# A change to a kernel

A Trainium2 kernel in raw Bass. Each change is traced through the code before it is run; then its result is given, and at the end why.

## The inputs

The reference program's inputs, by name, type and shape:

~~~text
x: float32 [32, 128, 128]
ctx_1024: float32 [32, 128, 128]
L0_attn_wq: float32 [16, 128, 8]
L0_attn_bq: float32 [16, 1, 8]
L0_attn_wk: float32 [16, 128, 8]
L0_attn_bk: float32 [16, 1, 8]
L0_attn_wv: float32 [16, 128, 8]
L0_attn_bv: float32 [16, 1, 8]
L0_attn_wo: float32 [128, 128]
L0_attn_bo: float32 [128]
L0_xattn_Wk: float32 [8, 8]
L0_xattn_Wq: float32 [8, 8]
L0_xattn_Wv: float32 [8, 8]
L0_xattn_Wo: float32 [128, 128]
L0_ffn_W1: float32 [512, 128]
L0_ffn_b1: float32 [512]
L0_ffn_W2: float32 [128, 512]
L0_ffn_b2: float32 [128]
~~~

## The kernel

This version passes the check below. Parts that the changes do not touch are left out, as marked.

~~~python
import struct
from contextlib import ExitStack
import concourse.bass as bass
from concourse import mybir
F32 = mybir.dt.float32
F16 = mybir.dt.float16
BF16 = mybir.dt.bfloat16
I16 = mybir.dt.int16
ALU = mybir.AluOpType
ACT = mybir.ActivationFunctionType
AXX = mybir.AxisListType.X
AX2 = mybir.AxisListType.XY
RMAX = bass.bass_isa.ReduceOp.max
B, S, D, H, E = 32, 128, 128, 16, 8
FF = 512
HALVES = 2
HH = H // HALVES
HQ = 4
PAIR = 2 * S
PAIRS = B // 2
SCALE = float(E) ** -0.5
EPS = 1e-5
NTERM = 3
GROUPS = 4
GROUPS_HALF = GROUPS // HALVES
GROUP_ROWS = 32
MAX_AT = GROUP_ROWS - 1
ROW_STEP = 4
MROW = 256.0
MROW_PAIR = struct.unpack("<f", struct.pack("<HH", 0x5C00, 0x5C00))[0]
Q_PARTS = (0, 0, 1)
K_PARTS = (0, 1, 0)
MAGIC = 12582912.0
NAMES = ("sq", "sk", "cq", "ck")
NHC = FF // 128
CH = 1024
NCH = B * S // CH
NU = NCH * NHC
NG = B // 4
RNG, TOP, SC, INV, ZR, ZU, ZP, LO, HI, OUT, ROUT, EOUT = range(12)
INT_TOP = 32000.0
PIECES = [(0, CH // 2), (CH // 2, CH // 2)] + [(c * CH, CH) for c in range(1, NCH)]
NP = len(PIECES)
INVERSE_AT, X_SCALES, H_SCALES = 5, 12, 17
DVE_PIECES = 3
DVE_ALONE = (1, 3, 5, 7)
MAKERS = ([u for u in range(NU) if u not in DVE_ALONE], list(DVE_ALONE))
INT_ORDER = [u for c in range(NCH) for u in sorted(range(c * NHC, (c + 1) * NHC), key=lambda u: u not in DVE_ALONE)]
LEAD_PAIRS = 6
ORDER = [("S", i) for i in range(LEAD_PAIRS)]
for _i in range(PAIRS - LEAD_PAIRS):
    ORDER += [("C", _i), ("S", LEAD_PAIRS + _i)]
ORDER += [("C", _i) for _i in range(PAIRS - LEAD_PAIRS, PAIRS)]
RING = 4
LOADS = 2
TASKS = 2 * B
FIRST_SLOT, LAST_SLOT = -5, TASKS + 3
QK_AT, V_AT, CK_AT, FILL_AT, VC_AT, BIAS_AT = 5, 4, 5, 4, 3, -1
XT_AT, XN_AT, CT_AT, CN_AT = 8, 3, 9, 6
Q_AT = 6
XT_LATER_AT, CQ_AT, X1_TURNED = 11, 8, 8
CROSS_RING_AT = (1, 3, 5, 11)
LEAD_SLOTS = 2
EXT_AT = [(4 * i, 4) for i in range(B // 4 - 1)] + [(B - 4, 2), (B - 2, 2)]
NEXT = len(EXT_AT)
EXT_SLOTS = {TASKS - 2: (0, 1), TASKS - 1: (2, 3), TASKS: (4, 5), TASKS + 1: (6,), TASKS + 2: (7,)}
class Task:
    def __init__(self, kind, m, pos):
        self.kind, self.m, self.pos = kind, m, pos
        self.pair, self.half = divmod(m, 2)
        self.ring = self.pair % RING
        self.par, self.place = pos % 2, pos % 4
    @property
    def q(self):
        return "sq" if self.kind == "S" else "cq"
    @property
    def k(self):
        return "sk" if self.kind == "S" else "ck"
SEQ = [Task(kind, 2 * i + half, 2 * at + half) for at, (kind, i) in enumerate(ORDER) for half in range(2)]
S_POS = {t.m: t.pos for t in SEQ if t.kind == "S"}
C_POS = {t.m: t.pos for t in SEQ if t.kind == "C"}
S_FIRST = {S_POS[2 * i]: i for i in range(PAIRS)}
C_FIRST = {C_POS[2 * i]: i for i in range(PAIRS)}
def task(k):
    return SEQ[k] if 0 <= k < TASKS else None
LATE_STATS = TASKS - 2
def late_stats(k):
    return task(k - 4) if k <= LATE_STATS else None
def outputs(k):
    if k <= LATE_STATS:
        places = [k - 5]
    elif k == LATE_STATS + 1:
        places = [k - 5, k - 4]
    else:
        places = [k - 4]
    return [task(p) for p in places if task(p) is not None]
def tasks_to(k):
    return min(max(k + 1, 0), TASKS)
def s_to(k):
    return sum(p <= k for p in S_POS.values())
def k_pair(k):
    return S_FIRST.get(k + QK_AT)
def q_pair(k):
    i = S_FIRST.get(k + Q_AT)
    if i is not None and i >= LEAD_PAIRS:
        return i
    i = S_FIRST.get(k + QK_AT)
    return i if i is not None and i < LEAD_PAIRS else None
def xT_pairs(k):
    ahead = [(i, XT_AT if i < LEAD_PAIRS else XT_LATER_AT) for i in range(LOADS, PAIRS)]
    return [i for i, at in ahead if S_POS[2 * i] - at == k]
def cq_pairs(k):
    free = [C_POS[2 * (i - 2)] - FILL_AT + 1 if i > 1 else FIRST_SLOT for i in range(PAIRS)]
    return [i for i in range(PAIRS) if max(C_POS[2 * i] - CQ_AT, S_POS[2 * i] + X1_TURNED, free[i]) == k]
def projections_at(k):
    found = (q_pair(k), k_pair(k), S_FIRST.get(k + V_AT), C_FIRST.get(k + CK_AT))
    return next((i for i in found if i is not None), None)
def over_slots(slot):
    for k in range(FIRST_SLOT, LAST_SLOT + 1):
        slot(k)
def decoder_layer(nc, xT, xN, cT, cN, wq, wk, wv, bq, bk, bv, woT_u, bo, Wk, Wq, Wv, woT_x,
                  w1T, b1, w2T, b2, out):
    with ExitStack() as ctx:
        def sb(name, shape, dt=F32):
            return ctx.enter_context(nc.sbuf_tensor(name, shape, dt))
        def sem(name):
            return ctx.enter_context(nc.semaphore(name))
# ... lines 128 to 141 left out
        minus_half = sb("minus_half", [128, 1])
        w1_sb, w2_sb = sb("w1_sb", [128, FF]), sb("w2_sb", [128, FF])
        w1_q, w2_q = sb("w1_q", [128, FF], BF16), sb("w2_q", [128, FF], BF16)
# ... lines 145 to 165 left out
        def v_aug(kind, ring, half):
            at = (2 * ring + half) * v_tile
            return v_words[kind][:, at:at + v_tile].rearrange("p (h c) -> p h c", h=H)
        def v_places(words_, i, first, count):
            return words_.rearrange("p (b i j c) -> p b i j c", i=2, j=4, c=32)[:, :, i, :, first:first + count]
        def v_pair(kind, ring):
            return v_words[kind][:, 2 * ring * v_tile:2 * (ring + 1) * v_tile]
# ... lines 173 to 182 left out
        x2_all = sb("x2_all", [128, B, D])
        x2_ext = sb("x2_ext", [128, 2, NEXT])
        hT = arena_h[:, :].rearrange("p (c t) -> p c t", c=NHC)
        hq = arena_q[:, :].bitcast(BF16).rearrange("p (c t) -> p c t", c=NHC)
        xqT = sb("xqT", [128, B * S], BF16)
        x_word = [sb(f"x_word{i}", [128, CH], I16) for i in range(2)]
        x_int = [sb(f"x_int{i}", [128, CH], BF16) for i in range(2)]
        ext = [sb(f"ext{i}", [128, 2]) for i in range(2)]
        top, top_diag = [sb(f"top{i}", [2, 1]) for i in range(2)], [sb(f"top_diag{i}", [2, 2]) for i in range(2)]
        qs = [sb(f"quant{i}", [128, 12]) for i in range(2)]
        h_ext = sb("h_ext", [128, 2, NU + 1])
        y_out = [sb(f"y_out{i}", [128, 4, D]) for i in range(4)]
        o_stats, o_mv = sb("o_stats", [128, 8, 6]), [sb(f"o_mv{i}", [128, 4, 2]) for i in range(4)]
        o_root, minus_col = [sb(f"o_root{i}", [128, 4, 4]) for i in range(4)], sb("minus_col", [128, 1])
        ident_out = sb("ident_out", [128, 128])
        ps = ctx.enter_context(nc.psum_tensor("ps", [128, 8 * 512], F32))
        def bank(i, n=1):
            return ps[:, 512 * i:512 * (i + n)]
        ps_s1 = bank(0, 2)
        ps_s2 = bank(2, 2)
        ps_u = bank(4)
        ps_t = bank(5)
        ps_x = bank(6)
        ps_o = ps_t[:, 2 * S:3 * S]
        ps_p = bank(7)
        ps_ext = bank(7)
        w_q, w_k, w_v, w_b = sem("wq_landed"), sem("wk_landed"), sem("wv_landed"), sem("bq_bk_landed")
        w_out, w_cross, w_ffn = sem("w_out_landed"), sem("w_cross_landed"), sem("w_ffn_landed")
# ... lines 211 to 214 left out
        s_stacks = {kind: [sem(f"stacks_{name}{i}_landed") for i in range(RING)] for kind, name in (("S", "self"), ("C", "cross"))}
# ... lines 216 to 224 left out
        w_ready, w_step, dve_step = sem("w_abs_ready"), sem("w_quant_step"), sem("dve_step")
# ... lines 226 to 236 left out
        split_done = {n: sem(f"split_{n}") for n in NAMES}
        xb, vc, mm = sem("x_bias_done"), sem("v_ctx_done"), sem("min_max_done")
        f_ext, f_et, f_top, f_all = (sem("extremes_done"), sem("extremes_turned"), sem("extremes_diagonal"),
                                     sem("extremes_shared"))
        w_magic, w_ints = sem("w_magic_done"), sem("w_ints_done")
        w_turned, w_diag, w_shared = sem("w_abs_turned"), sem("w_abs_diagonal"), sem("w_abs_shared")
        f_xm, f_xi, f_xt, f_xo = (sem("x_words_done"), sem("x_int_done"), sem("x_int_turned"), sem("xqT_done"))
        f_h, f_g, f_mx = sem("ffn1_done"), sem("gelu_done"), sem("h_extreme_done")
        f_hm, f_hd, f_hi = sem("h_words_act"), sem("h_words_dve"), sem("h_int_done")
        f_out, f_zr, f_ru = sem("out_scale_done"), sem("zero_point_done"), sem("out_root_unit_done")
        f_lh, q_step, f_xp = sem("h_bounds_done"), sem("pool_scale_step"), sem("x_int_pool_done")
        f_b, f_id, f_y = sem("x2_bias_done"), sem("ident_out_done"), sem("ffn2_done")
        f_bs, f_ag, f_ve, f_rx, f_sh = (sem("o_stats_done"), sem("o_mean_var_done"), sem("o_var_eps_done"),
                                        sem("o_root_done"), sem("o_shift_done"))
        f_za, f_zd = sem("o_normalised_act"), sem("o_normalised_dve")
        block = ctx.enter_context(nc.Block())
        def made_before(u):
            return MAKERS[u in DVE_ALONE].index(u)
        def h_words(u, first=0, count=CH):
            j = made_before(u)
            if j < 2:
                place = xqT[:, (2 * (u in DVE_ALONE) + j) * CH:][:, 0:CH].bitcast(I16)
            else:
                c, hc = divmod(MAKERS[u in DVE_ALONE][j - 2], NHC)
                place = hT[:, hc, c * CH:(c + 1) * CH].bitcast(I16)[:, 0:CH]
            return place[:, first:first + count]
        def low_words(tile):
            return tile.bitcast(mybir.dt.int16).rearrange("p (t w) -> p t w", w=2)[:, :, 0]
        def out_order(tile):
            return tile.rearrange("p (h e) -> p e h", h=H)
        def by_group(tile):
            return tile.rearrange("p (e g a) -> p g e a", g=GROUPS, a=HQ)
        def in_groups(tile):
            return tile.rearrange("p (g e a) -> p g e a", g=GROUPS, a=HQ)
        def need(eng, semaphore, count):
            if count > 0:
                eng.wait_ge(semaphore, count)
        def landed(i, ring, each=16):
            return (i // ring + 1) * each
        def stacks_landed(name, i):
            return s_stacks["S" if name[0] == "s" else "C"][i % RING], landed(i, RING, 2 * 16 * NTERM)
        def split(eng, name, full, i):
            hi, lo = parts[name][i % 2][:, 0, :], parts[name][i % 2][:, 1, :]
            if i > 1:
                eng.wait_ge(*stacks_landed(name, i - 2))
            eng.tensor_tensor(hi, full, zero_col[:, 0:1].broadcast_to([128, PAIR]), ALU.add).then_inc(split_hi[name], 1)
            eng.wait_ge(split_hi[name], i + 1)
            eng.tensor_tensor(lo, full, hi, ALU.subtract).then_inc(split_done[name], 1)
        @block.sync
        def _(sp):
            def load_xT(i):
                if i >= LOADS:
                    sp.wait_ge(pvv, i - LOADS + 1)
                sp.dma_start(xT_in[i % LOADS][:, :], xT[:, i * PAIR:(i + 1) * PAIR]).then_inc(s_xT[i % LOADS], 16)
            def load_xN(i):
                if i >= RING:
                    sp.wait_ge(xb, i - RING + 1)
                sp.dma_start(xN_in[i % RING][:, :, :],
                             xN[2 * i:2 * i + 2].rearrange("b s d -> s b d")).then_inc(s_xN[i % RING], 16)
            def load_cT(i):
                if i >= LOADS:
                    sp.wait_ge(pck, i - LOADS + 1)
                sp.dma_start(cT_in[i % LOADS][:, :], cT[:, i * PAIR:(i + 1) * PAIR]).then_inc(s_cT[i % LOADS], 16)
            def load_cN(i):
                if i >= LOADS:
                    sp.wait_ge(vc, i - LOADS + 1)
                sp.dma_start(cN_in[i % LOADS][:, :, :],
                             cN[2 * i:2 * i + 2].rearrange("b s d -> s b d")).then_inc(s_cN[i % LOADS], 16)
            def fill(name, which, i):
                sp.wait_ge(split_done[name], i + 1)
                for t, part in enumerate(which):
                    sp.dma_start(stack[name][i % RING][t::ROW_STEP, :, :],
                                 parts[name][i % 2][:, part, :]).then_inc(stacks_landed(name, i)[0], 16)
            def ring_free(pos, i):
                if i >= RING:
                    sp.wait_ge(p2, 2 * pos[2 * (i - RING) + 1] + 2)
# ... lines 313 to 318 left out
            def setup_loads():
                for dst, src in ((bv_sb, bv), (wo_self, woT_u), (bo_wide, bo.partition_broadcast(128))):
                    sp.dma_start(dst[:, :], src).then_inc(w_out, 16)
                load_xN(0)
            def ffn_loads():
                sp.dma_start(w1_sb[:, :], w1T).then_inc(w_ffn, 16)
                sp.dma_start(w2_sb[:, :].rearrange("p (c n) -> p c n", c=NHC),
                             w2T.rearrange("(c p) n -> p c n", p=128)).then_inc(w_ffn, 16)
                sp.dma_start(b1_sb[:, :], b1).then_inc(w_ffn, 16)
                sp.dma_start(b2_wide[:, :], b2.partition_broadcast(128)).then_inc(w_ffn, 16)
# ... lines 329 to 359 left out
            for g in range(NG):
                if g < NG - 1:
                    sp.wait_ge(f_za, g + 1)
                else:
                    sp.wait_ge(f_zd, 1)
                sp.dma_start(out[4 * g:4 * g + 4].rearrange("b s d -> s b d"), y_out[g % 4][:, :, :]).then_inc(s_out[g % 4], 16)
            for i in range(4):
                sp.wait_ge(s_out[i], 16 * (NG // 4))
        @block.gpsimd
        def _(pool):
# ... lines 370 to 374 left out
            pool.memset(minus_col[:, :], -1.0)
            pool.memset(magic_col[:, :], MAGIC).then_inc(columns, 1)
            pool.memset(ident[:, :], 0.0)
            pool.memset(head_mask[:, :, :], 1.0).then_inc(mask_step, 1)
# ... lines 379 to 386 left out
            def v_ones(words_):
                for i in range(2):
                    last = pool.memset(v_places(words_, i, 16 * i + E, E), 1.0)
                last.then_inc(v_ready, 1)
            rest = v_words["S"][:, 2 * v_tile:]
# ... lines 392 to 395 left out
            def blocks():
# ... lines 397 to 407 left out
                pool.tensor_tensor(bv_wide[:, :], bv_sb[:, 0:1].broadcast_to([128, 128]),
                                   zero_col[:, 0:1].broadcast_to([128, 128]), ALU.add).then_inc(blks, 1)
            def cross_ring(r):
                pool.memset(v_pair("C", r), 0.0).then_inc(v_zeroed, 1)
                pool.memset(stack_words["ck"][r], MROW_PAIR)
                pool.memset(stack_words["cq"][r], 0.0).then_inc(c_cleared, 1)
                pool.wait_ge(v_zeroed, 2 + r)
                v_ones(v_pair("C", r))
            def slot(k):
                for v in outputs(k):
                    pool.wait_ge(ag, v.pos + 1)
                    pool.tensor_tensor(var_eps[v.par][:, :], mean_var[v.place][:, 1:2], eps_col[:, :], ALU.add).then_inc(ve, 1)
                    pool.wait_ge(ve, v.pos + 1)
                    need(pool, xn, v.pos - 3)
                    pool.tensor_tensor(rstd[v.place][:, :], var_eps[v.par][:, :], minus_half[:, :], ALU.pow).then_inc(rq, 1)
                i = S_FIRST.get(k + FILL_AT)
                if i:
# ... lines 425 to 430 left out
                if i is not None:
# ... lines 432 to 436 left out
                    pool.tensor_tensor(x_bias[i % RING][:, :, :], xN_in[i % RING][:, :, :],
                                       bias_self[:, :].unsqueeze(1).broadcast_to([128, 2, D]), ALU.add).then_inc(xb, 1)
                i = C_FIRST.get(k + VC_AT)
                if i is not None:
# ... lines 441 to 465 left out
            for i in range(DVE_PIECES, NP):
# ... lines 467 to 469 left out
                pool.tensor_scalar(x_int[i % 2][:, 0:n], x_word[i % 2][:, 0:n], qs[0][:, HI:HI + 1],
                                   qs[0][:, LO:LO + 1], ALU.min, ALU.max).then_inc(f_xp, 1)
            def x2_bias(c):
                t = x2_all[:, c * 8:(c + 1) * 8, :]
                pool.tensor_tensor(t, t, b2_wide[:, :].unsqueeze(1).broadcast_to([128, 8, D]),
                                   ALU.add).then_inc(f_b, 1)
            for c in range(NCH):
                pool.wait_ge(f_xi, DVE_PIECES)
                pool.wait_ge(f_xp, NP - DVE_PIECES)
                x2_bias(c)
            def out_scale():
                c = lambda n: qs[1][:, n:n + 1]
                pool.wait_ge(dve_step, X_SCALES + 3)
                pool.tensor_scalar(c(SC), c(RNG), 1e-8, None, ALU.max).then_inc(q_step, 1)
                pool.wait_ge(q_step, 1)
                pool.tensor_tensor(c(OUT), c(SC), w_scale[:, 1:2], ALU.mult).then_inc(f_out, 1)
                pool.wait_ge(f_zr, 1)
                pool.tensor_scalar(c(ZU), c(ZR), -MAGIC, -128.0, ALU.add, ALU.add).then_inc(q_step, 1)
                pool.wait_ge(q_step, 2)
                pool.tensor_scalar(c(ZP), c(ZU), -128.0, 127.0, ALU.max, ALU.min).then_inc(q_step, 1)
                pool.wait_ge(q_step, 3)
                pool.tensor_scalar(c(LO), c(ZP), -1.0, -128.0, ALU.mult, ALU.add)
                pool.tensor_scalar(c(HI), c(ZP), -1.0, 127.0, ALU.mult, ALU.add).then_inc(f_lh, 1)
                pool.wait_ge(f_ru, 1)
                pool.tensor_tensor(ident_out[:, :], ident[:, :], c(ROUT).broadcast_to([128, 128]), ALU.mult).then_inc(f_id, 1)
                pool.tensor_tensor(c(EOUT), c(ROUT), c(ROUT), ALU.mult).then_inc(q_step, 1)
                pool.wait_ge(q_step, 4)
                pool.tensor_tensor(c(EOUT), c(EOUT), eps_col[:, :], ALU.mult).then_inc(q_step, 1)
            out_scale()
            for g in range(NG):
                r = o_root[g % 4]
                mv = o_mv[g % 4]
                if g == 0:
                    pool.wait_ge(q_step, 5)
                pool.wait_ge(f_ag, 4 * (g + 1))
                if g >= 4:
                    pool.wait_ge(f_za, g - 3)
                pool.tensor_tensor(r[:, 0, :], mv[:, :, 1], qs[1][:, EOUT:EOUT + 1].broadcast_to([128, 4]), ALU.add).then_inc(f_ve, 1)
                pool.tensor_tensor(r[:, 3, :], mv[:, :, 0], minus_col[:, 0:1].broadcast_to([128, 4]), ALU.mult)
                pool.wait_ge(f_ve, g + 1)
                pool.tensor_tensor(r[:, 1, :], r[:, 0, :], minus_half[:, 0:1].broadcast_to([128, 4]), ALU.pow).then_inc(f_rx, 1)
                pool.wait_ge(f_rx, g + 1)
                pool.tensor_tensor(r[:, 2, :], r[:, 3, :], r[:, 1, :], ALU.mult).then_inc(f_sh, 1)
        @block.scalar
        def _(act):
# ... lines 515 to 518 left out
            for j, w in enumerate((Wk, Wq, Wv)):
                act.dma_start(small_w[:, j, :], w.unsqueeze(0).broadcast_to([H, E, E])).then_inc(w_cross, 16)
            def slot(k):
                a, z, w, v, nxt = task(k), task(k - 1), task(k - 2), task(k - 6), task(k + 1)
# ... lines 523 to 580 left out
                if k == 3:
                    act.wait_ge(w_step, 3)
                    for j, w in enumerate((w1_sb, w2_sb)):
                        act.activation(w[:, :], w[:, :], ACT.Identity, bias=magic_col[:, :],
                                       scale=w_inv[:, j:j + 1]).then_inc(w_magic, 1)
                if v is not None and v.kind == "S":
                    if w is None:
                        act.wait_ge(tx, v.m + 1)
                    need(act, split_done["cq"], v.pair - RING + 1)
                    act.copy(cq_full[v.ring][:, v.half * S:v.half * S + S], ps_x[:, 2 * S:3 * S]).then_inc(txe, 1)
            over_slots(slot)
            act.preload_act_table(ACT.Gelu)
            def x_to_words(i):
                at, n = PIECES[i]
                if i >= 2:
                    act.wait_ge(f_xi, i - 1)
                act.activation(x_word[i % 2][:, 0:n], x2_all[:, :, :].rearrange("p b d -> p (b d)")[:, at:at + n],
                               ACT.Copy, scale=qs[0][:, INV:INV + 1]).then_inc(f_xm, 1)
            def xqT_out(i):
                at, n = PIECES[i]
                act.wait_ge(f_xt, i + 1)
                act.copy(xqT[:, at:at + n], bank(i % 2).bitcast(BF16)[:, 0:n]).then_inc(f_xo, 1)
            def gelu(u, tok, src):
                c, hc = divmod(u, NHC)
                act.activation(hT[:, hc, tok], src, ACT.Gelu, bias=b1_sb[:, hc:hc + 1],
                               scale=qs[0][:, OUT:OUT + 1]).then_inc(f_g, 1)
            act.wait_ge(dve_step, INVERSE_AT)
            x_to_words(0)
            x_to_words(1)
            xqT_out(0)
            xqT_out(1)
            act.wait_ge(dve_step, X_SCALES)
            for i in range(2):
                act.wait_ge(f_h, i + 1)
                gelu(0, slice(i * 512, (i + 1) * 512), bank(2 + i))
            x_to_words(2)
            for u in range(1, NU):
                c, hc = divmod(u, NHC)
                act.wait_ge(f_h, u + 2)
                gelu(u, slice(c * CH, (c + 1) * CH), bank(2 + 2 * (u % 3), 2))
                if hc == 1 and c == 0:
                    x_to_words(3)
                if hc == 0 and 1 <= c < NCH - 2:
                    x_to_words(c + 3)
                if hc == 1 and c + 1 < NCH:
                    xqT_out(c + 2)
            act.preload_act_table_set("natural_log_exp_and_others")
            act.wait_ge(dve_step, X_SCALES + INVERSE_AT)
            def h_to_words(u):
                c, hc = divmod(u, NHC)
                h = hT[:, hc, c * CH:(c + 1) * CH]
                need(act, f_hm, made_before(u) - 1)
                act.activation(h_words(u), h, ACT.Copy, scale=qs[1][:, INV:INV + 1]).then_inc(f_hm, 1)
            def o_norm(g):
                r = o_root[g % 4]
                act.wait_ge(f_sh, g + 1)
                if g >= 4:
                    act.wait_ge(s_out[g % 4], 16 * (g // 4))
                for b in range(4):
                    last = act.activation(out_order(y_out[g % 4][:, b, :]),
                                          bank(g)[:, b * D:(b + 1) * D].rearrange("p (e h) -> p e h", h=H), ACT.Identity,
                                          bias=r[:, 2, b:b + 1], scale=r[:, 1, b:b + 1])
                last.then_inc(f_za, 1)
            for u in range(NU):
                if u not in DVE_ALONE:
# ... lines 646 to 649 left out
        def _(dve):
# ... lines 651 to 659 left out
            def pair_0():
                dve.wait_ge(b_turned, 1)
                dve.tensor_copy(bqk_sb[:, :], ps_t[:, 0:2]).then_inc(b_ready, 1)
                dve.wait_ge(columns, 1)
                for i, (name, full) in enumerate((("sq", q_full), ("sk", k_full))):
                    dve.wait_ge(eqk, i + 1)
                    split(dve, name, full[:, :], 0)
                dve.memset(stack_words["sk"][1], MROW_PAIR)
                dve.memset(stack_words["sq"][1], 0.0).then_inc(cleared, 1)
                dve.wait_ge(masks, 1)
                dve.tensor_copy(ident_b[:, :], ident[:, :])
            def folded_weights():
                dve.wait_ge(pe_setup, 1)
                dve.tensor_tensor(bias_self[:, :], ps_t[:, 0:D], bo_wide[:, :], ALU.add)
                dve.tensor_copy(g_cross[:, :], ps_t[:, D:2 * D])
                dve.tensor_copy(wo_cross[:, :], ps_t[:, 2 * D:3 * D]).then_inc(folded, 1)
            def weight_extremes():
                dve.wait_ge(w_ffn, 16 * 4)
                for j, w in enumerate((w1_sb, w2_sb)):
                    dve.tensor_reduce(w_abs[:, j:j + 1], w[:, :], AXX, ALU.max, apply_absolute_value=True).then_inc(w_ready, 1)
            quantised = [0]
            def own_step(ins):
                quantised[0] += 1
                ins.then_inc(w_step, 1)
                dve.wait_ge(w_step, quantised[0])
            def weight_top():
                dve.wait_ge(w_turned, 1)
                own_step(dve.tensor_reduce(w_top[:, :], ps_t[0:2, 2 * S:3 * S], AXX, ALU.max))
                dve.tensor_scalar(w_top_diag[:, :], ident[0:2, 0:2], w_top[:, 0:1], None, ALU.mult).then_inc(w_diag, 1)
            def weight_scale():
                dve.wait_ge(w_shared, 1)
                own_step(dve.tensor_scalar(w_scale[:, :], ps_t[:, 3 * S:3 * S + 2], 1.0 / 127.0, 1e-8, ALU.mult, ALU.max))
            def weight_ints():
                for j, (w, q) in enumerate(((w1_sb, w1_q), (w2_sb, w2_q))):
                    dve.wait_ge(w_magic, j + 1)
                    dve.tensor_scalar(q[:, :], low_words(w[:, :]), -127.0, 127.0, ALU.max, ALU.min).then_inc(w_ints, 1)
            def x2_extremes(i):
                first, count = EXT_AT[i]
                rows = x2_all[:, first:first + count, :]
                dve.wait_ge(xn, C_POS[first + count - 1] + 1)
                dve.tensor_reduce(x2_ext[:, 0, i:i + 1], rows, AX2, ALU.max).then_inc(mm, 1)
                dve.tensor_reduce(x2_ext[:, 1, i:i + 1], rows, AX2, ALU.min, negate=True).then_inc(mm, 1)
            def slot(k):
                b, w, x, late = task(k + 2), task(k - 2), task(k - 3), late_stats(k)
                def statistics(t):
                    dve.wait_ge(yy, t.pos + 1)
                    dve.bn_stats(stats[t.par][:, :], y_sb[t.place][:, :]).then_inc(bs, 1)
                def mean_variance(t):
                    dve.wait_ge(bs, t.pos + 1)
                    dve.bn_aggr(mean_var[t.place][:, :], stats[t.par][:, :]).then_inc(ag, 1)
                def new_x(t):
                    dve.wait_ge(rq, t.pos + 1)
                    if t.kind == "S":
                        dst, src = in_groups(x1_all[:, t.m, :]), by_group(y_sb[t.place][:, :])
                    else:
                        dst, src = x2_all[:, t.m, :], y_sb[t.place][:, :]
                    dve.tensor_scalar(dst, src, mean_var[t.place][:, 0:1], rstd[t.place][:, :],
                                      ALU.subtract, ALU.mult).then_inc(xn, 1)
                def maximum(half):
                    if b is None:
                        return
                    dve.wait_ge(p1, 2 * b.pos + (half + 1))
                    dve.tensor_reduce(neg_max[b.par][:, HH * half:HH * half + HH],
                                      ps_s1.rearrange("p (h k) -> p h k", h=HH), AXX, ALU.max,
                                      negate=True).then_inc(mx, 1)
                if k == -5:
                    pair_0()
                maximum(0)
                if w is not None:
                    u = ps_t[:, 0:2 * S].rearrange("p (h c) -> p h c", c=16)
                    dve.wait_ge(tu, w.pos + 1)
                    dve.reciprocal(r_sum[:, :], u[:, :, E]).then_inc(rs, 1)
                if late is not None:
                    statistics(late)
                if k > LATE_STATS:
                    for t in outputs(k):
                        new_x(t)
                if w is not None:
                    dve.wait_ge(rs, w.pos + 1)
                    dve.tensor_tensor(att[:, :, :], u[:, :, 0:E], r_sum[:, :].unsqueeze(2).broadcast_to([128, H, E]),
                                      ALU.mult).then_inc(an, 1)
                if k == 1:
                    folded_weights()
                if k == 2:
# ... lines 744 to 750 left out
                if x is not None:
                    if w is None:
                        dve.wait_ge(oo, x.pos + 1)
                    if x.kind == "S":
                        if x.half == 0:
                            dve.wait_ge(xb, x.pair + 1)
                        dst, own, residual = y_sb[x.place][:, :], ps_o, x_bias[x.ring][:, x.half, :]
                    else:
                        dst, own, residual = (by_group(y_sb[x.place][:, :]), by_group(ps_o),
                                              in_groups(x1_all[:, x.m, :]))
                    dve.tensor_tensor(dst, own, residual, ALU.add).then_inc(yy, 1)
                if k <= LATE_STATS:
                    for t in outputs(k):
                        new_x(t)
                if late is not None:
                    mean_variance(late)
                if k >= LATE_STATS and x is not None:
                    statistics(x)
                    mean_variance(x)
                if k == 4:
                    weight_ints()
                for i in EXT_SLOTS.get(k, ()):
                    x2_extremes(i)
            over_slots(slot)
            step = [0]
            def own(ins):
                step[0] += 1
                ins.then_inc(dve_step, 1)
                dve.wait_ge(dve_step, step[0])
            def shared_extremes(i):
                dve.wait_ge(f_et, i + 1)
                own(dve.tensor_reduce(top[i][:, :], ps_ext[0:2, 0:128], AXX, ALU.max))
                dve.tensor_scalar(top_diag[i][:, :], ident[0:2, 0:2], top[i][:, 0:1], None, ALU.mult).then_inc(f_top, 1)
                dve.wait_ge(f_all, i + 1)
            def scales(i):
                q, e = qs[i], ps_ext[:, 128:130]
                c = lambda n: q[:, n:n + 1]
                step[0] += 1
                dve.tensor_scalar(c(RNG), e[:, 0:1], e[:, 1:2], 1.0 / 255.0, ALU.add, ALU.mult).then_inc(dve_step, 1)
                own(dve.tensor_scalar(c(TOP), e[:, 0:1], e[:, 1:2], 1.0 / INT_TOP, ALU.max, ALU.mult))
                own(dve.scalar_tensor_tensor(out=c(TOP), in0=c(RNG), scalar=1e-8, in1=c(TOP), op0=ALU.max, op1=ALU.max))
                own(dve.reciprocal(c(INV), c(TOP)))
                if i == 1:
                    dve.tensor_scalar(c(ZR), e[:, 1:2], c(INV), MAGIC, ALU.mult, ALU.add).then_inc(f_zr, 1)
                    dve.wait_ge(f_out, 1)
                    dve.reciprocal(c(ROUT), c(OUT)).then_inc(f_ru, 1)
                    return
                own(dve.tensor_scalar(c(SC), c(RNG), 1e-8, None, ALU.max))
                own(dve.tensor_scalar(c(ZR), e[:, 1:2], c(INV), MAGIC, ALU.mult, ALU.add))
                own(dve.tensor_scalar(c(ZU), c(ZR), -MAGIC, -128.0, ALU.add, ALU.add))
                own(dve.tensor_scalar(c(ZP), c(ZU), -128.0, 127.0, ALU.max, ALU.min))
                own(dve.tensor_scalar(c(LO), c(ZP), -1.0, -128.0, ALU.mult, ALU.add))
                own(dve.tensor_scalar(c(HI), c(ZP), -1.0, 127.0, ALU.mult, ALU.add))
                own(dve.tensor_tensor(c(OUT), c(SC), w_scale[:, i:i + 1], ALU.mult))
            x2_extremes(NEXT - 1)
            dve.wait_ge(mm, 2 * NEXT)
            dve.tensor_reduce(ext[0][:, :], x2_ext[:, :, :], AXX, ALU.max).then_inc(f_ext, 1)
            shared_extremes(0)
            scales(0)
            assert step[0] == X_SCALES
            def x_ints(i):
                n = PIECES[i][1]
                dve.wait_ge(f_xm, i + 1)
                if i >= 2:
                    dve.wait_ge(f_xt, i - 1)
                dve.tensor_scalar(x_int[i % 2][:, 0:n], x_word[i % 2][:, 0:n], qs[0][:, LO:LO + 1],
                                  qs[0][:, HI:HI + 1], ALU.max, ALU.min).then_inc(f_xi, 1)
            def h_extremes(col, h):
                dve.wait_ge(f_g, col + 1)
                dve.tensor_reduce(h_ext[:, 0, col:col + 1], h, AXX, ALU.max).then_inc(f_mx, 1)
                dve.tensor_reduce(h_ext[:, 1, col:col + 1], h, AXX, ALU.min, negate=True).then_inc(f_mx, 1)
            x_ints(0)
            x_ints(1)
            for i in range(2):
                h_extremes(i, hT[:, 0, i * 512:(i + 1) * 512])
            x_ints(2)
            for u in range(1, NU):
                c, hc = divmod(u, NHC)
                h_extremes(u + 1, hT[:, hc, c * CH:(c + 1) * CH])
            dve.wait_ge(f_mx, 2 * (NU + 1))
            dve.tensor_reduce(ext[1][:, :], h_ext[:, :, :], AXX, ALU.max).then_inc(f_ext, 1)
            shared_extremes(1)
            scales(1)
            def own_words(u):
                c, hc = divmod(u, NHC)
                need(dve, f_hd, made_before(u) - 1)
                dve.tensor_scalar(h_words(u), hT[:, hc, c * CH:(c + 1) * CH], qs[1][:, INV:INV + 1], None, ALU.mult).then_inc(f_hd, 1)
            def h_ints(u, first=0, count=CH):
                c, hc = divmod(u, NHC)
                tok = slice(c * CH + first, c * CH + first + count)
                if u in DVE_ALONE:
                    dve.wait_ge(f_hd, DVE_ALONE.index(u) + 1)
                else:
                    dve.wait_ge(f_hm, made_before(u) + 1)
                dve.tensor_scalar(hq[:, hc, tok], h_words(u, first, count), qs[1][:, LO:LO + 1], qs[1][:, HI:HI + 1],
                                  ALU.max, ALU.min).then_inc(f_hi, 1)
            def o_sums(g):
                dve.wait_ge(f_y, g + 1)
                if g >= 2:
                    dve.wait_ge(f_ag, 4 * (g - 1))
                for b in range(4):
                    dve.bn_stats(o_stats[:, 4 * (g % 2) + b, :], bank(g)[:, b * D:(b + 1) * D]).then_inc(f_bs, 1)
                if g >= 4:
                    dve.wait_ge(f_sh, g - 3)
                for b in range(4):
                    dve.wait_ge(f_bs, 4 * g + b + 1)
                    dve.bn_aggr(o_mv[g % 4][:, b, :], o_stats[:, 4 * (g % 2) + b, :]).then_inc(f_ag, 1)
            for c in range(NCH - 1):
                units = INT_ORDER[c * NHC:(c + 1) * NHC]
# ... lines 860 to 862 left out
                if c == 0:
                    dve.wait_ge(f_lh, 1)
                for u in units:
                    h_ints(u)
                if c >= 1:
                    o_sums(2 * c - 2)
                    o_sums(2 * c - 1)
            assert step[0] == H_SCALES
            for half in range(2):
                for u in INT_ORDER[(NCH - 1) * NHC:]:
                    h_ints(u, half * (CH // 2), CH // 2)
                if half == 0:
                    o_sums(NG - 4)
                    o_sums(NG - 3)
            o_sums(NG - 2)
            o_sums(NG - 1)
            g = NG - 1
            dve.wait_ge(f_rx, NG)
            dve.wait_ge(s_out[g % 4], 16 * (g // 4))
            for b in range(4):
                last = dve.tensor_scalar(out_order(y_out[g % 4][:, b, :]),
                                         bank(g)[:, b * D:(b + 1) * D].rearrange("p (e h) -> p e h", h=H),
                                         o_mv[g % 4][:, b, 0:1], o_root[g % 4][:, 1, b:b + 1], ALU.subtract, ALU.mult)
            last.then_inc(f_zd, 1)
        @block.tensor
        def _(pe):
            def turn_bqk():
                pe.wait_ge(columns, 1)
                pe.wait_ge(w_b, 32)
                for j in range(2):
                    last = pe.matmul(ps_t[:, j:j + 1], bqk_row[0:1, j, :], one_cell[0:1, 0:1], start=True, stop=True,
                                     skip_group_check=True)
                last.then_inc(b_turned, 1)
            def setup_products():
                pe.wait_ge(blks, 1)
                pe.wait_ge(b_ready, 1)
                pe.matmul(ps_t[:, 0:D], bv_wide[:, :], wo_self[:, :], start=True, stop=True, skip_group_check=True)
                pe.matmul(ps_t[:, D:2 * D], blk_k[:, :], blk_q[:, :].rearrange("p (g a e) -> p g e a", g=GROUPS, a=HQ),
                          start=True, stop=True, skip_group_check=True)
                pe.matmul(ps_t[:, 2 * D:3 * D], blk_v[:, :], wo_raw[:, :], start=True, stop=True,
                          skip_group_check=True).then_inc(pe_setup, 1)
            def slot(k):
                b, a, z, w, x, v, nxt = (task(k + 2), task(k), task(k - 1), task(k - 2), task(k - 3), task(k - 6),
                                         task(k + 1))
                def operands(t):
                    tok = slice(t.half * S, t.half * S + S)
                    return stack[t.q][t.ring][:, :, tok], stack[t.k][t.ring][:, :, tok]
# ... lines 910 to 956 left out
                def projections(k):
# ... lines 958 to 976 left out
                    if kk is not None:
# ... lines 978 to 980 left out
                        pe.matmul(ps_p[:, PAIR:2 * PAIR], wk_g[:, :], xT_in[kk % LOADS][:, :], start=True, stop=True,
                                  skip_group_check=True).then_inc(pqk, 2 if q == kk else 1)
                    if vv is not None:
                        if vv == 0:
# ... lines 985 to 989 left out
                    if ck is not None:
# ... lines 991 to 993 left out
                        pe.matmul(ps_p[:, 0:PAIR], g_cross[:, :], cT_in[ck % LOADS][:, :], start=True, stop=True,
                                  skip_group_check=True).then_inc(pck, 1)
                def last_read_of_turns():
                    if task(k - 7) is not None and task(k - 7).kind == "S":
                        pe.wait_ge(txe, s_to(k - 7))
                    else:
                        need(pe, tae, tasks_to(k - 3))
# ... lines 1001 to 1015 left out
                if x is not None:
# ... lines 1017 to 1019 left out
                    pe.matmul(ps_o, attT[:, :], (wo_self if x.kind == "S" else wo_cross)[:, :],
                              start=True, stop=True, skip_group_check=True).then_inc(oo, 1)
                if w is not None:
                    if z is None:
# ... lines 1024 to 1037 left out
                if w is not None:
# ... lines 1039 to 1043 left out
                    if w.pos == 0:
                        pe.wait_ge(w_diag, 1)
                        pe.matmul(ps_t[:, 3 * S:3 * S + 2], ones_2[:, :], w_top_diag[:, :], start=True, stop=True,
                                  skip_group_check=True).then_inc(w_shared, 1)
                if v is not None and v.kind == "S":
                    pe.wait_ge(xn, v.pos + 1)
# ... lines 1050 to 1053 left out
            def turn_x(i):
                if i < DVE_PIECES:
                    pe.wait_ge(f_xi, i + 1)
                else:
                    pe.wait_ge(f_xp, i - DVE_PIECES + 1)
                if i >= 2:
                    pe.wait_ge(f_xo, i - 1)
                for b in range(PIECES[i][1] // S):
                    last = pe.transpose(bank(i % 2).bitcast(BF16)[:, b * S:(b + 1) * S],
                                        x_int[i % 2][:, b * S:(b + 1) * S], ident_b[:, :])
                last.then_inc(f_xt, 1)
            def share_extremes(i):
                pe.wait_ge(f_ext, i + 1)
                pe.transpose(ps_ext[0:2, 0:128], ext[i][:, :], ident[:, :]).then_inc(f_et, 1)
                pe.wait_ge(f_top, i + 1)
                pe.matmul(ps_ext[:, 128:130], ones_2[:, :], top_diag[i][:, :], start=True, stop=True,
                          skip_group_check=True).then_inc(f_all, 1)
            share_extremes(0)
            pe.wait_ge(w_ints, 2)
            turn_x(0)
            turn_x(1)
            for u in range(NU):
                c, hc = divmod(u, NHC)
                if u >= 3:
                    pe.wait_ge(f_g, u - 1)
                for i in range(2):
                    pe.wait_ge(f_xo, i + 1 if u == 0 else c + 2)
                    last = pe.matmul(bank(2 + 2 * (u % 3) + i), w1_q[:, hc * 128:(hc + 1) * 128],
                                     xqT[:, c * CH + i * 512:c * CH + (i + 1) * 512], start=True, stop=True)
                    if u == 0 or i == 1:
                        last.then_inc(f_h, 1)
                if hc == 1 and c < NCH - 1:
                    turn_x(c + 2)
            pe.wait_ge(f_g, NU + 1)
            share_extremes(1)
            def residual(g):
                pe.wait_ge(f_b, g // 2 + 1)
                pe.matmul(bank(g), ident_out[:, :], x2_all[:, 4 * g:4 * g + 4, :].rearrange("p b d -> p (b d)"),
                          start=True, stop=False, skip_group_check=True)
            pe.wait_ge(f_id, 1)
            pe.wait_ge(f_g, NU + 1)
            residual(0)
            residual(1)
            for g in range(NG):
                c = g // 2
                pe.wait_ge(f_hi, (c + 1) * NHC if g < NG - 1 else NU + NHC)
                for b in range(4):
                    for hc in range(NHC):
                        tok = (4 * g + b) * S
                        last = pe.matmul(bank(g)[:, b * D:(b + 1) * D], hq[:, hc, tok:tok + S],
                                         w2_q[:, hc * D:(hc + 1) * D], start=False, stop=(hc == NHC - 1),
                                         skip_group_check=True)
                last.then_inc(f_y, 1)
                if g + 2 < NG:
                    residual(g + 2)
def kernel(**inputs):
# ... lines 1110 to 1116 left out
    def by_e(v):
        return v.reshape(*v.shape[:-1], H, E).swapaxes(-1, -2).reshape(v.shape)
# ... lines 1119 to 1142 left out
    args = [nc.dram_tensor(n, v.shape, _mybir.dt.from_np(v.dtype), kind="ExternalInput").ap()
            for n, v in arrays.items()]
    out = nc.dram_tensor("out_dram", (B, S, D), _mybir.dt.float32, kind="ExternalOutput").ap()
# ... lines 1146 to 1149 left out
~~~

## The check

Each version is built for the chip and then run in the instruction-level simulator with its race detector on. The run must end, and the outputs must be finite and agree with the reference within bounds. A version can fail by a data race, a semaphore race, a deadlock, NaN or inf, wrong values, a read of memory that it has not written, or a refusal by the build. The simulator fills memory that was never written with NaN and refuses most reads of bytes that still belong to an earlier tile.

## Change 1, to the kernel above

~~~diff
--- before.py
+++ after.py
@@ -37,12 +37,12 @@
 NCH = B * S // CH
 NU = NCH * NHC
 NG = B // 4
-RNG, TOP, SC, INV, ZR, ZU, ZP, LO, HI, OUT, ROUT, EOUT = range(12)
+RNG, TOP, SC, INV, ZR, ZU, LO, HI, OUT, ROUT, EOUT = range(11)
 INT_TOP = 32000.0
 PIECES = [(0, CH // 2), (CH // 2, CH // 2)] + [(c * CH, CH) for c in range(1, NCH)]
 NP = len(PIECES)
-INVERSE_AT, X_SCALES, H_SCALES = 5, 12, 17
-DVE_PIECES = 3
+INVERSE_AT, X_SCALES, H_SCALES = 5, 11, 16
+DVE_PIECES = 2
 DVE_ALONE = (1, 3, 5, 7)
 MAKERS = ([u for u in range(NU) if u not in DVE_ALONE], list(DVE_ALONE))
 INT_ORDER = [u for c in range(NCH) for u in sorted(range(c * NHC, (c + 1) * NHC), key=lambda u: u not in DVE_ALONE)]
@@ -84,6 +84,7 @@
 def task(k):
     return SEQ[k] if 0 <= k < TASKS else None
 LATE_STATS = TASKS - 2
+SUM_AHEAD = TASKS + 2
 def late_stats(k):
     return task(k - 4) if k <= LATE_STATS else None
 def outputs(k):
@@ -189,7 +190,7 @@
         x_int = [sb(f"x_int{i}", [128, CH], BF16) for i in range(2)]
         ext = [sb(f"ext{i}", [128, 2]) for i in range(2)]
         top, top_diag = [sb(f"top{i}", [2, 1]) for i in range(2)], [sb(f"top_diag{i}", [2, 2]) for i in range(2)]
-        qs = [sb(f"quant{i}", [128, 12]) for i in range(2)]
+        qs = [sb(f"quant{i}", [128, 11]) for i in range(2)]
         h_ext = sb("h_ext", [128, 2, NU + 1])
         y_out = [sb(f"y_out{i}", [128, 4, D]) for i in range(4)]
         o_stats, o_mv = sb("o_stats", [128, 8, 6]), [sb(f"o_mv{i}", [128, 4, 2]) for i in range(4)]
@@ -243,7 +244,7 @@
         f_xm, f_xi, f_xt, f_xo = (sem("x_words_done"), sem("x_int_done"), sem("x_int_turned"), sem("xqT_done"))
         f_h, f_g, f_mx = sem("ffn1_done"), sem("gelu_done"), sem("h_extreme_done")
         f_hm, f_hd, f_hi = sem("h_words_act"), sem("h_words_dve"), sem("h_int_done")
-        f_out, f_zr, f_ru = sem("out_scale_done"), sem("zero_point_done"), sem("out_root_unit_done")
+        f_le, f_out, f_zr, f_ru = sem("last_out_var_eps_done"), sem("out_scale_done"), sem("zero_point_done"), sem("out_root_unit_done")
         f_lh, q_step, f_xp = sem("h_bounds_done"), sem("pool_scale_step"), sem("x_int_pool_done")
         f_b, f_id, f_y = sem("x2_bias_done"), sem("ident_out_done"), sem("ffn2_done")
         f_bs, f_ag, f_ve, f_rx, f_sh = (sem("o_stats_done"), sem("o_mean_var_done"), sem("o_var_eps_done"),
@@ -484,12 +485,11 @@
                 pool.wait_ge(q_step, 1)
                 pool.tensor_tensor(c(OUT), c(SC), w_scale[:, 1:2], ALU.mult).then_inc(f_out, 1)
                 pool.wait_ge(f_zr, 1)
-                pool.tensor_scalar(c(ZU), c(ZR), -MAGIC, -128.0, ALU.add, ALU.add).then_inc(q_step, 1)
+                pool.tensor_scalar(c(ZU), c(ZR), -1.0, MAGIC, ALU.mult, ALU.add).then_inc(q_step, 1)
                 pool.wait_ge(q_step, 2)
-                pool.tensor_scalar(c(ZP), c(ZU), -128.0, 127.0, ALU.max, ALU.min).then_inc(q_step, 1)
+                pool.tensor_scalar(c(LO), c(ZU), 0.0, -255.0, ALU.min, ALU.max).then_inc(q_step, 1)
                 pool.wait_ge(q_step, 3)
-                pool.tensor_scalar(c(LO), c(ZP), -1.0, -128.0, ALU.mult, ALU.add)
-                pool.tensor_scalar(c(HI), c(ZP), -1.0, 127.0, ALU.mult, ALU.add).then_inc(f_lh, 1)
+                pool.tensor_scalar(c(HI), c(LO), 1.0, 255.0, ALU.mult, ALU.add).then_inc(f_lh, 1)
                 pool.wait_ge(f_ru, 1)
                 pool.tensor_tensor(ident_out[:, :], ident[:, :], c(ROUT).broadcast_to([128, 128]), ALU.mult).then_inc(f_id, 1)
                 pool.tensor_tensor(c(EOUT), c(ROUT), c(ROUT), ALU.mult).then_inc(q_step, 1)
@@ -501,6 +501,12 @@
                 mv = o_mv[g % 4]
                 if g == 0:
                     pool.wait_ge(q_step, 5)
+                if g == NG - 1:
+                    pool.wait_ge(f_le, 1)
+                    for b in (0, 2):
+                        pool.tensor_tensor(r[:, 1, b:b + 2], r[:, 0, b:b + 2], minus_half[:, 0:1].broadcast_to([128, 2]),
+                                           ALU.pow).then_inc(f_rx, 1)
+                    break
                 pool.wait_ge(f_ag, 4 * (g + 1))
                 if g >= 4:
                     pool.wait_ge(f_za, g - 3)
@@ -592,7 +598,9 @@
             act.preload_act_table(ACT.Gelu)
             def x_to_words(i):
                 at, n = PIECES[i]
-                if i >= 2:
+                if i - 2 >= DVE_PIECES:
+                    act.wait_ge(f_xp, i - 1 - DVE_PIECES)
+                elif i >= 2:
                     act.wait_ge(f_xi, i - 1)
                 act.activation(x_word[i % 2][:, 0:n], x2_all[:, :, :].rearrange("p b d -> p (b d)")[:, at:at + n],
                                ACT.Copy, scale=qs[0][:, INV:INV + 1]).then_inc(f_xm, 1)
@@ -618,12 +626,10 @@
                 c, hc = divmod(u, NHC)
                 act.wait_ge(f_h, u + 2)
                 gelu(u, slice(c * CH, (c + 1) * CH), bank(2 + 2 * (u % 3), 2))
-                if hc == 1 and c == 0:
-                    x_to_words(3)
-                if hc == 0 and 1 <= c < NCH - 2:
+                if hc == 2 and c + 1 < NCH:
+                    xqT_out(c + 2)
+                if hc == 2 and c + 2 < NCH:
                     x_to_words(c + 3)
-                if hc == 1 and c + 1 < NCH:
-                    xqT_out(c + 2)
             act.preload_act_table_set("natural_log_exp_and_others")
             act.wait_ge(dve_step, X_SCALES + INVERSE_AT)
             def h_to_words(u):
@@ -731,7 +737,7 @@
                     dve.reciprocal(r_sum[:, :], u[:, :, E]).then_inc(rs, 1)
                 if late is not None:
                     statistics(late)
-                if k > LATE_STATS:
+                if LATE_STATS < k != SUM_AHEAD:
                     for t in outputs(k):
                         new_x(t)
                 if w is not None:
@@ -767,6 +773,9 @@
                 if k >= LATE_STATS and x is not None:
                     statistics(x)
                     mean_variance(x)
+                if k == SUM_AHEAD:
+                    for t in outputs(k):
+                        new_x(t)
                 if k == 4:
                     weight_ints()
                 for i in EXT_SLOTS.get(k, ()):
@@ -795,13 +804,14 @@
                     dve.wait_ge(f_out, 1)
                     dve.reciprocal(c(ROUT), c(OUT)).then_inc(f_ru, 1)
                     return
+                step[0] += 1
+                dve.tensor_scalar(c(ZR), e[:, 1:2], c(INV), MAGIC, ALU.mult, ALU.add).then_inc(dve_step, 1)
                 own(dve.tensor_scalar(c(SC), c(RNG), 1e-8, None, ALU.max))
-                own(dve.tensor_scalar(c(ZR), e[:, 1:2], c(INV), MAGIC, ALU.mult, ALU.add))
-                own(dve.tensor_scalar(c(ZU), c(ZR), -MAGIC, -128.0, ALU.add, ALU.add))
-                own(dve.tensor_scalar(c(ZP), c(ZU), -128.0, 127.0, ALU.max, ALU.min))
-                own(dve.tensor_scalar(c(LO), c(ZP), -1.0, -128.0, ALU.mult, ALU.add))
-                own(dve.tensor_scalar(c(HI), c(ZP), -1.0, 127.0, ALU.mult, ALU.add))
+                step[0] += 1
+                dve.tensor_scalar(c(ZU), c(ZR), -1.0, MAGIC, ALU.mult, ALU.add).then_inc(dve_step, 1)
                 own(dve.tensor_tensor(c(OUT), c(SC), w_scale[:, i:i + 1], ALU.mult))
+                own(dve.tensor_scalar(c(LO), c(ZU), 0.0, -255.0, ALU.min, ALU.max))
+                own(dve.tensor_scalar(c(HI), c(LO), 255.0, None, ALU.add))
             x2_extremes(NEXT - 1)
             dve.wait_ge(mm, 2 * NEXT)
             dve.tensor_reduce(ext[0][:, :], x2_ext[:, :, :], AXX, ALU.max).then_inc(f_ext, 1)
@@ -819,11 +829,10 @@
                 dve.wait_ge(f_g, col + 1)
                 dve.tensor_reduce(h_ext[:, 0, col:col + 1], h, AXX, ALU.max).then_inc(f_mx, 1)
                 dve.tensor_reduce(h_ext[:, 1, col:col + 1], h, AXX, ALU.min, negate=True).then_inc(f_mx, 1)
-            x_ints(0)
-            x_ints(1)
+            for i in range(DVE_PIECES):
+                x_ints(i)
             for i in range(2):
                 h_extremes(i, hT[:, 0, i * 512:(i + 1) * 512])
-            x_ints(2)
             for u in range(1, NU):
                 c, hc = divmod(u, NHC)
                 h_extremes(u + 1, hT[:, hc, c * CH:(c + 1) * CH])
@@ -877,9 +886,13 @@
             o_sums(NG - 2)
             o_sums(NG - 1)
             g = NG - 1
-            dve.wait_ge(f_rx, NG)
+            dve.wait_ge(f_ag, 4 * NG)
+            dve.tensor_scalar(o_root[g % 4][:, 0, :], o_mv[g % 4][:, :, 1], qs[1][:, EOUT:EOUT + 1], None,
+                              ALU.add).then_inc(f_le, 1)
             dve.wait_ge(s_out[g % 4], 16 * (g // 4))
             for b in range(4):
+                if b % 2 == 0:
+                    dve.wait_ge(f_rx, NG + b // 2)
                 last = dve.tensor_scalar(out_order(y_out[g % 4][:, b, :]),
                                          bank(g)[:, b * D:(b + 1) * D].rearrange("p (e h) -> p e h", h=H),
                                          o_mv[g % 4][:, b, 0:1], o_root[g % 4][:, 1, b:b + 1], ALU.subtract, ALU.mult)
@@ -1082,16 +1095,22 @@
                                      xqT[:, c * CH + i * 512:c * CH + (i + 1) * 512], start=True, stop=True)
                     if u == 0 or i == 1:
                         last.then_inc(f_h, 1)
-                if hc == 1 and c < NCH - 1:
+                if hc == 2 and c < NCH - 1:
                     turn_x(c + 2)
+            def unread_products(count):
+                for _ in range(count):
+                    pe.matmul(bank(0), w1_q[:, 0:128], w2_q[:, :], start=True, stop=True)
             pe.wait_ge(f_g, NU + 1)
+            pe.wait_ge(f_xo, NP)
+            pe.wait_ge(f_mx, 2 * (NU + 1) - 6)
+            unread_products(10)
             share_extremes(1)
+            unread_products(8)
             def residual(g):
                 pe.wait_ge(f_b, g // 2 + 1)
                 pe.matmul(bank(g), ident_out[:, :], x2_all[:, 4 * g:4 * g + 4, :].rearrange("p b d -> p (b d)"),
                           start=True, stop=False, skip_group_check=True)
             pe.wait_ge(f_id, 1)
-            pe.wait_ge(f_g, NU + 1)
             residual(0)
             residual(1)
             for g in range(NG):
~~~

### Trace

**1. The hunks in order.**
- Constants: `ZP` goes, `qs` has 11 columns, `X_SCALES` 11, `H_SCALES` 16, `DVE_PIECES` 2.
- `SUM_AHEAD` = 66. `qs` tiles shrink. New semaphore `f_le`.
- Pool `out_scale`: ZU, LO and HI formulas.
- Pool last group: at g = 7, waits `f_le`, two `pow` halves into `o_root[3]` row 1, then `break`.
- ACT `x_to_words` waits; ACT places of `xqT_out` and `x_to_words`.
- DVE: `new_x` at slot 66 moves behind the statistics of task 63.
- DVE `scales`: new order and formulas. `x_ints(2)` goes.
- DVE tail: writes `o_root[3]` row 0, increments `f_le`, waits `f_rx` 8 and 9.
- PE: `turn_x` at `hc == 2`; 18 products into bank 0; a repeated `f_g` wait goes.

**2. Counts of `dve_step`.** `shared_extremes(0)` gives 1. RNG is 2, the TOP steps 3 and 4, INV 5, so `INVERSE_AT` holds. ZR is 6 without a wait, and SC is 7 with `wait_ge(dve_step, 7)`, which covers ZR before ZU reads it. ZU is 8, OUT 9 with a wait, which covers ZU before LO. LO is 10 and HI 11, matching the assert. The second pass gives 12, 13, 14, 15, 16 = `H_SCALES`. ACT waits 11 + 5 = 16, which is INV. Pool waits 14, which is the first TOP; RNG at 13 is complete by then.

**3. Are the bounds the same numbers?** Old LO = -clamp(r - 128, -128, 127) - 128 = clamp(-r, -255, 0). New ZU = MAGIC - ZR = -r, and `ALU.min` 0 with `ALU.max` -255 gives the same. HI = LO + 255 equals the old -zp + 127. Pool's `HI` reads `LO` behind `wait_ge(q_step, 3)`, and the `q_step` counts stay 1 to 5. Column 10 is EOUT in an 11-column tile. The values agree.

**4. Pieces.** `NCH` = 4 and `NP` = 5: DVE makes pieces 0 and 1, Pool 2, 3 and 4. `x_to_words(2)` waits `f_xi` 1, (3) waits `f_xi` 2, and (4) has 4 - 2 >= 2, so it waits `f_xp` 1, piece 2 done. Each frees the right `x_word`. The body's three lines before Pool's `tensor_scalar` are left out. Piece 2's words come from ACT after `f_xi` 1, hence after the LO and HI of `scales(0)`.

**5. Could the new places lock?** On ACT, u = 2 does `xqT_out(2)` then `x_to_words(3)`; u = 6 does `xqT_out(3)` and `x_to_words(4)`; u = 10 does `xqT_out(4)`. On PE, `turn_x(2)` follows u = 2 and needs `f_xp` 1, from words made after gelu 0. `turn_x(3)` follows u = 6 and needs piece 3, whose words came at ACT's u = 2. `turn_x(4)` follows u = 10 and needs words from ACT's u = 6. PE's u = 4, 8 and 12 wait `f_xo` 3, 4 and 5, each supplied at u = 2, 6 and 10. ACT's gelu(2) needs `f_h` 4, incremented before `turn_x(2)`. No cycle. `x2_bias` waits `f_xi` 2 and `f_xp` 3; the latter implies all five ACT reads of `x2_all`.

**6. Slot 66 on DVE.** Here w is None, x is task 63, and `outputs(66)` is task 62. The sum writes `y_sb[3]`, while `new_x(62)` reads `y_sb[2]`, `mean_var[2]` and `rstd[2]`. `bn_aggr` of 63 writes `mean_var[3]`, whose Pool reader of task 59 ended before `rq` 60, awaited at slot 63. Pool's task 62 needs `ag` 63 from slot 65. `x2_extremes(7)` needs `xn` 62, already met. Most of PE's slot is left out; the printed parts show no wait of task 63's product on `xn` 63.

**7. The unread products.** They read `w1_q` and `w2_q` (`w_ints` 2 awaited), bf16 by bf16, 128 by 512, one fp32 bank. Does bank 0 still have a reader? `pe.wait_ge(f_xo, NP)` closes the `xqT_out` reads. `f_mx` at 28 is reached by DVE alone, up to 34. The later DVE reads of `ps_ext` are in bank 7, so bank 0 has no partner in collision. `residual(0)` starts a fresh group behind them; matmuls complete in program order by the Trainium skill's TensorE page. The dropped `f_g` wait stands earlier in the same queue.

**8. The last group, values.** DVE waits `f_ag` 32, then adds EOUT to the variances into `o_root[3][:, 0, :]`. EOUT came from Pool before g = 0; `o_sums(7)` waited `f_sh` 4, so DVE is ordered after it and after Pool's g = 3 use of row 0. Pool's increments bring `f_rx` from 7 to 8 and 9, and DVE waits 8 at b = 0 and 9 at b = 2. The mean is read from `o_mv`, so row 2 is not needed. No lock: `f_le` comes before DVE's wait on `s_out`.

**9. What did the `break` take away?** It skips `pool.wait_ge(f_za, g - 3)`, at g = 7 the wait for `f_za` 4. Row 1 of `o_root[3]` was last used by group 3: `o_norm(3)` on ACT reads `scale=r[:, 1, b:b + 1]` and increments `f_za` to 4. Pool now writes `r[:, 1, b:b + 2]` of that tile. Does another chain order the two?
- Pool's own last `f_za` wait is at g = 6, value 3: groups 0 to 2 only.
- `f_le` comes from DVE. In `o_sums(7)` DVE waited `f_y` 8, `f_ag` 24 and `f_sh` 4. `f_sh` 4 is what lets `o_norm(3)` begin; it says nothing of its end.
- `f_y` 8 follows PE work on bank 7. Eight groups use eight banks, so PE never waits on `f_za`; its `f_hi` wait depends on `f_hm` and `f_hd`.
- `dve.wait_ge(s_out[g % 4], 16 * (g // 4))` would imply `f_za` 4 through SP's DMA of group 3, but it stands after the `f_le` increment, and Pool does not wait on it.

**10. Could ACT's queue supply the order through `f_hm`?** ACT's last lines (646 to 649) are left out. Group 6's sums come after every `h_ints`, hence after the last `h_to_words`, so at least the last `o_norm` must follow that loop. Four lines must hold the call, the `o_norm` calls and the vector decorator, which points to a plain loop behind all `h_to_words`. Then `f_hm` 12 does not cover `o_norm(3)`. The DVE write to row 0 has no such partner, since ACT reads rows 1 and 2.

**11. Weighing.** Scales, pieces, slot 66 and bank 0 close. What remains is Pool's `pow` of group 7 writing `o_root[3]` row 1 against ACT's read for group 3, with no semaphore between them. In time the read probably comes well before, so values would likely be right, but the race detector asks for an order. The forecast is a data race on that tile, with the unseen ACT lines as the reservation.

Verdict before the run: it fails with a data race (chance of passing: 14 in 100).

### Result

The version failed with a data race.

~~~text
RaceCondition: Single-core race (core 0)
WRITE(o_root3) without proper synchronization with prior op READ(o_root3) which is Activation instruction #559, but this WRITE is only synchronized with Activation instructions through #558.
Prior Instruction I-2543 : ACT Activation wait:S[o_shift_done]>=4 out=[dt.float32@y_out3_set:[[512, 128], [1, 8], [8, 16]]] in=[dt.float32@ps_set+1536:[[4096, 128], [1, 128]], dt.float32@o_root3_set+8:[[16, 128], [1, 1]], dt.float32@o_root3_set+4:[[16, 128], [1, 1]], 0] func=ActivationFunctionType.Identity 
Current Instruction I-1369 :  PL TensorTensor wait:S[last_out_var_eps_done]>=1 out=[dt.float32@o_root3_set+4:[[16, 128], [1, 2]]] in=[dt.float32@o_root3_set:[[16, 128], [1, 2]], dt.float32@minus_half_set:[[1, 128], [0, 2]]] op=AluOpType.pow  update:S[o_root_done]++1
~~~

## Trying a fix

Step 9 found it. Instruction I-1369 is the first half `pow`, writing `o_root3` offset 4 behind `f_le` alone; Activation #559 is an `o_norm(3)` read of that scale. The repair supplies `f_za` 4, which the `break` skips, inside the last-group branch.

~~~diff
--- before.py
+++ after.py
@@ -503,4 +503,5 @@
                     pool.wait_ge(q_step, 5)
                 if g == NG - 1:
+                    pool.wait_ge(f_za, g - 3)
                     pool.wait_ge(f_le, 1)
                     for b in (0, 2):
~~~

`f_za` reaches 4 at the last activation of group 3, so all four reads of row 1 precede both `pow` writes. That activation needs only `f_sh` 4, supplied before Pool reaches g = 7, and no `y_out` wait, so no new cycle appears. No count or space changes. Row 0 is not read by ACT, and DVE's `f_sh` 4 covers Pool's old use. The remaining risk is a second fault in the left-out piece or slot lines. Chance of passing: 91 in 100.

The patched version passed the check.

The run confirms that `f_za` 4 was the missing order and that no second fault stood behind it in the simulator; the patched version was not run on a chip. The patch cures the fault and keeps every line of the change. It gives up only the freedom of group 7's `pow` pair to run beside group 3's normalisation.

## Why change 1 failed

The deciding rule comes from the code and the message: the end of the last read on another engine of the bytes being rewritten in a reused tile must be ordered before the new write, by a wait on it or through a chain of waits. Before the change, Pool's `pool.wait_ge(f_za, g - 3)` ran in group 7 too and protected the tile. The Trainium skill's architecture page calls unsynchronised access a real hazard, so a lagging ACT on a chip could normalise group 3 with group 7's root; whether timing allows it was not run.

The trace in hindsight. The forecast was right. Step 9 decided it, and the message bears out the tile, the row and the reader that it named.

The counts of steps 2, 5, 7, 8 and 9 hold when recounted: `dve_step` 11 and 16, `f_xo` 3, 4 and 5, `f_mx` 28 of 34, `f_rx` 8 and 9, `f_ag` 24 and 32, and `f_sh` 4.

Step 10 inferred ACT's tail from left-out lines; the result settles that no hidden order reaches #559. Steps 4 and 6 also leaned on partly unseen Pool and PE bodies. The patched version keeps those changes and passes, so the simulator accepts them. No second fault was named.

To carry over. When one trip of a loop over rotating tiles gets its own branch with an early `break`, list the waits it skips and check that each reused tile's last reader on another engine of the bytes being rewritten is still awaited, directly or through a chain of waits, before the new write; a semaphore that let that reader start does not cover its end.
